# A change to a kernel

A Trainium2 kernel in raw Bass. Each change is traced through the code before it is run; then its result is given, and at the end why.

## The inputs

From the reference program:

~~~python
kernel_name = 'mk_prb_d1_jaxref_r8_b86ce2'
_drawn_inputs = setup_inputs
def setup_inputs(seed: int=0):
    np.random.seed(seed)
    _w = jnp.asarray
    def _L0_attn_setup():
        import jax, jax.numpy as jnp
        import numpy as np
        LN_EPS = 1e-05
        DENOM_EPS = 1e-06
        NUM_HEADS = 16
        def _layer_norm(x, gamma, beta):
            mu = jnp.mean(x, axis=-1, keepdims=True)
            var = jnp.mean(jnp.square(x - mu), axis=-1, keepdims=True)
            return (x - mu) * jax.lax.rsqrt(var + LN_EPS) * gamma + beta
        key = jax.random.key(seed)
        k1, k2, k3 = jax.random.split(key, 3)
        B, L, D = (4, 512, 128)
        x = jax.random.normal(k1, (B, L, D), dtype=jnp.float32)
        gamma = jnp.ones((D,), dtype=jnp.float32)
        beta = jnp.zeros((D,), dtype=jnp.float32)
        Wqkv = jax.random.normal(k2, (D, 3 * D), dtype=jnp.float32) / np.sqrt(D)
        Wout = jax.random.normal(k3, (D, D), dtype=jnp.float32) / np.sqrt(D)
        return {'x': x, 'gamma': gamma, 'beta': beta, 'Wqkv': Wqkv, 'Wout': Wout}
    _L0_attn_in = _L0_attn_setup()
    def _L0_ffn_setup():
        import jax, jax.numpy as jnp
        import numpy as np
        B, C, D = (2, 256, 128)
        I = 256
        E, K = (8, 2)
        CF = 1.25
        key = jax.random.key(seed)
        k1, k2, k3, k4 = jax.random.split(key, 4)
        scale = 0.02
        return {'hidden_states': jax.random.normal(k1, (B, C, D), jnp.float32), 'Wg': jax.random.normal(k2, (E, D), jnp.float32) * scale, 'W1': jax.random.normal(k3, (E, D, 2 * I), jnp.float32) * scale, 'W2': jax.random.normal(k4, (E, I, D), jnp.float32) * scale}
    _L0_ffn_in = _L0_ffn_setup()
    _d = {'L0_attn_x': _L0_attn_in['x'], 'L0_attn_gamma': _L0_attn_in['gamma'], 'L0_attn_beta': _L0_attn_in['beta'], 'L0_attn_Wqkv': _L0_attn_in['Wqkv'], 'L0_attn_Wout': _L0_attn_in['Wout'], 'L0_ffn_Wg': _L0_ffn_in['Wg'], 'L0_ffn_W1': _L0_ffn_in['W1'], 'L0_ffn_W2': _L0_ffn_in['W2']}
    _x0 = _d['L0_attn_x']
    _d['L0_attn_x'] = jax.random.normal(jax.random.fold_in(jax.random.key(seed), 1), (2, 1024, 128), dtype=_x0.dtype)
    del _x0
    return _d
def setup_inputs(seed=0):
    import zlib
    import numpy as np
    out = dict(_drawn_inputs(seed))
    spreads = {'L0_attn_gamma': (1.0, 0.6), 'L0_attn_beta': (0.0, 0.492)}
    factors = {'L0_ffn_Wg': 8.0, 'L0_ffn_W1': 8.0, 'L0_ffn_W2': 8.0}
    for name, (base, spread) in spreads.items():
        noise = np.random.default_rng([zlib.crc32(name.encode()), seed]).standard_normal(out[name].shape)
        drawn = base * np.exp(spread * noise) if base else spread * noise
        out[name] = jnp.asarray(drawn.astype(out[name].dtype))
    for name, factor in factors.items():
        out[name] = (out[name] * factor).astype(out[name].dtype)
    return out
~~~

## The kernel

This version passes the check below. Parts that the changes do not touch are left out, as marked.

~~~python
from contextlib import ExitStack
import concourse.bass as bass
from concourse import mybir
F32 = mybir.dt.float32
F32R = mybir.dt.float32r
F16 = mybir.dt.float16
BF16 = mybir.dt.bfloat16
I32 = mybir.dt.int32
ALU = mybir.AluOpType
ACT = mybir.ActivationFunctionType
AX = mybir.AxisListType
P = 128
LN_EPS = 1e-5
DENOM_EPS = 1e-6
HEADS = 16
TOP_K = 2
CAPACITY_FACTOR = 1.25
GROUP = 4
DENSE = 1
EARLY = 2
KV_LAG = 6
QUERIES_AT = {5: 0, 7: 1}
RESULTS_AT = 2
CHUNKS = ((0, 4), (4, 16))
BUSY = (0, 0, 0, 0)
W1_IN_QKV = {4: 1}
LOW_X_IN_QKV = {0: 2, 2: 3}
LOW_IN_QKV = {6: 1}
W1_IN_STEP = {(0, 1): 2, (2, 1): 3, (4, 0): 4, (6, 0): 5, (8, 0): 6, (10, 0): 7}
LOW_IN_STEP = {(1, 1): 2, (3, 1): 3, (5, 1): 4, (7, 1): 5, (9, 1): 6, (11, 1): 7}
SUMS_IN_STEP = {(1, 1): (("dense", 0),), (2, 1): (("first", 0), ("kept", 1)), (4, 1): (("first", 1), ("kept", 3)), (6, 1): (("first", 2), ("kept", 5)),
                (8, 1): (("first", 3), ("kept", 7)), (10, 1): (("early", 0),), (12, 1): (("early", 1),),
                (14, 1): (("choice", 0),), (15, 1): (("choice", 1), ("dense", 15))}
DROPPED = 16384.0
FIRST_PARTS = ((0, 2), (2, 3))
PARTS = ((0, 3), (3, 2))
LAST = 2
TOKEN, RANKS, GATES, ROW = 128, 129, 131, 136
def moe_attention_block(nc, x, gamma, beta, wqkv, wout, wg_t, w1, w2, out):
    B, L, D = x.shape
    N = B * L
    E, _, F2 = w1.shape
    F = F2 // 2
    T = N // P
    G = T // GROUP
    TB = L // P
    CAP = int(N * TOP_K * CAPACITY_FACTOR / E)
    ST = CAP // P
    R = E - DENSE
    RT = R * ST
    HD = D // HEADS
    FC = F // P
    QKV = 3 * D
    KVW = D + HEADS
    assert D == P and CAP % P == 0 and sum(n for _, n in PARTS) == ST == sum(n for _, n in FIRST_PARTS)
    assert N <= 2048 and FC == 2
    assert CHUNKS[-1][1] == T and all(t % GROUP == 0 for chunk in CHUNKS for t in chunk)
    assert TOKEN == D and DENSE == 1
    routed_steps = [(e, j0, nj) for e in range(DENSE, E) for j0, nj in (FIRST_PARTS if e == DENSE else PARTS)]
    all_token_steps = [(e, g * GROUP, GROUP, None) for e in range(DENSE) for g in range(G)]
    steps = [all_token_steps[EARLY]] + [(e, j0, nj, r) for r, (e, j0, nj) in enumerate(routed_steps)] \
        + all_token_steps[EARLY + 1:]
    S = len(steps)
    step_of_routed = [s for s in range(S) if steps[s][3] is not None]
    assert step_of_routed == list(range(1, S - 1))
    U = T // 2
    pieces = []
    for u in range(U + 2):
        pieces += ([("numerators", u)] if u < U else []) \
            + ([("transposes", u - 1)] if 0 <= u - 1 < U else []) \
            + ([("projection", u - 2)] if u >= 2 else [])
    pe_pieces = [("numerators", 0), ("numerators", 1)]
    for u in range(U + 2):
        pe_pieces += ([("numerators", u + 2)] if u + 2 < U else []) \
            + ([("transposes", u - 1)] if 0 <= u - 1 < U else []) \
            + ([("projection", u - 2)] if u >= 2 else [])
    sum_tiles, sums_with = [], {}
    def note_sum(name, tiles):
        sum_tiles.append(tiles)
        sums_with[name] = len(sum_tiles)
    for kind, u in pieces:
        if kind == "projection" and u % 2 == 0:
            note_sum((kind, u), (2 * u, 2 * u + 1))
    for s in range(S):
        for c in range(FC):
            for kind, i in SUMS_IN_STEP.get((s, c), ()):
# ... lines 87 to 90 left out
                elif kind == "choice":
                    for g in range(G):
                        note_sum((kind, i, g), tuple(range(g * GROUP, (g + 1) * GROUP)))
                else:
                    for j in range(GROUP):
                        note_sum((kind, i), ((all_token_steps if kind == "early" else steps)[i][1] + j,))
    for i in range(LAST):
        for g in range(G):
            note_sum(("last", i, g), tuple(range(g * GROUP, (g + 1) * GROUP)))
    def earlier_sum(index, tiles):
        return max([i + 1 for i in range(index) if set(sum_tiles[i]) & set(tiles)], default=0)
    def by_partition(ap):
        return ap.rearrange("b l d -> (b l) d").rearrange("(g p j) d -> p g j d", p=P, j=GROUP)
    x_tiles = by_partition(x)
    out_tiles = by_partition(out)
    x_slots = nc.dram_tensor("x_slots", [R * CAP + TOP_K * N, ROW], F32).ap()
    x_slots_tiles = x_slots[0:R * CAP, :].rearrange("(r p j) w -> p r j w", p=P, j=ST)
    spare = nc.dram_tensor("spare", [P, ROW], F32).ap()
    y_rows = nc.dram_tensor("y_rows", [TOP_K * N + 2 * CAP, D], F32).ap()
    y_last = [nc.dram_tensor(f"y_last{i}", [TOP_K * N + 2 * CAP, D], F32).ap() for i in range(LAST)]
    y_rows_tiles = y_rows[0:TOP_K * N, :].rearrange("(k p t) d -> p k t d", p=P, t=T)
    y_last_tiles = [y[0:N, :].rearrange("(p t) d -> p t d", p=P) for y in y_last]
    with ExitStack() as ctx:
        def sb(name, shape, dt=F32):
            return ctx.enter_context(nc.sbuf_tensor(name, shape, dt))
        def sem(name):
            return ctx.enter_context(nc.semaphore(name))
        xs = sb("xs", [P, T, D])
        acc = xs
        xa = sb("xa", [P, T, ROW])
        xn = xa[:, :, 0:D]
        xT_hi = sb("xT_hi", [P, N], F32R)
        xT_lo = sb("xT_lo", [P, N], F32R)
        w1_raw = sb("w1_raw", [P, E, F2])
        w1_hi = sb("w1_hi", [P, E, F2], F32R)
        w1_lo = sb("w1_lo", [P, E, F2], F32R)
# ... lines 127 to 143 left out
        rank = sb("rank", [P, T, E])
        vacant = sb("vacant", [P, 2, ST, ROW])
        zeros = sb("zeros", [P, D])
        spare_i = sb("spare_i", [P, 1], I32)
# ... lines 148 to 173 left out
        no_slot = sb("no_slot", [P, TOP_K, T])
        gate_dense = sb("gate_dense", [P, T])
        gate_part = sb("gate_part", [P, T])
        gate_pair = sb("gate_pair", [P, RT, TOP_K])
        gate_slot = sb("gate_slot", [P, RT])
        choice_row = sb("choice_row", [P, RT])
        target_i = sb("target_i", [P, RT], I32)
        rows = sb("rows", [P, RT, ROW])
        xg_hi = [sb(f"xg_hi{i}", [P, 3 * P], F32R) for i in range(2)]
        xg_lo = [sb(f"xg_lo{i}", [P, 3 * P], F32R) for i in range(2)]
        y_early = sb("y_early", [P, EARLY, GROUP * P])
        gelu = [sb(f"gelu{i}", [P, GROUP * P]) for i in range(2)]
        hid = [sb(f"hid{i}", [P, FC, GROUP * P]) for i in range(2)]
        pre = sb("pre", [P, T, 2 * D])
        wqkv_g, beta_cols = (pre[:, 0:2, :].rearrange("p t n -> p (t n)")[:, a:b] for a, b in ((0, QKV), (QKV, QKV + P)))
        xT = pre[:, T // 2:T, :].rearrange("p t n -> p (t n)")
        val = sb("val", [P, T, D + 2])
        expo = sb("expo", [P, T, 2 * D])
        qT = sb("qT", [P, N])
        state = [sb(f"state{b}", [P, KVW]) for b in range(B)]
        den = [sb(f"den{i}", [P, 2, HEADS]) for i in range(4)]
        den_inv = [sb(f"den_inv{i}", [P, 2, HEADS]) for i in range(2)]
        att = [sb(f"att{i}", [P, 2, D]) for i in range(2)]
        v_bias = [att[b][:, 0, :] for b in range(B)]
        attT = [sb(f"attT{i}", [P, 2 * P]) for i in range(2)]
        fetched = expo[:, :, :].rearrange("p (k h) c -> p k (h c)", k=2).rearrange("p k (t d) -> p k t d", d=D)
        fetched_last = (pre[:, 0:T // 2, :].rearrange("p t (h d) -> p (t h) d", d=D),
                        qT[:, :].rearrange("p (t d) -> p t d", d=D))
        bank_x = [ctx.enter_context(nc.psum_tensor(f"bank_x{i}", [P, 512], F32)) for i in range(2)]
        bank_h = [ctx.enter_context(nc.psum_tensor(f"bank_h{i}", [P, 512], F32)) for i in range(4)]
        bank_y = ctx.enter_context(nc.psum_tensor("bank_y", [P, 512], F32))
        bank_a = ctx.enter_context(nc.psum_tensor("bank_a", [P, 512], F32))
        logit_bank = [bank[:, 384:384 + (t1 - t0) * E].rearrange("p (t e) -> p t e", e=E)
                      for bank, (t0, t1) in zip((bank_y, bank_a), CHUNKS)]
        before_bank = [bank[:, 0:(t1 - t0) * E].rearrange("p (t e) -> p t e", e=E)
                       for bank, (t0, t1) in zip((bank_h[3], bank_y), CHUNKS)]
        numerator_bank = (bank_h[0], bank_h[1], bank_y, bank_a)
        kv_bank = (bank_y, bank_a)
        projection_bank = (bank_h[2], bank_h[3])
        down_bank = (bank_y, bank_a)
        x_in = [sem(f"x_in{g}") for g in range(G)]
        small_in = sem("small_in")
        w1_in = [sem(f"w1_in{i}") for i in range(E // 2)]
        w2_in = [sem(f"w2_in{i}") for i in range(2)]
        vacant_stored = sem("vacant_stored")
        zeros_stored = sem("zeros_stored")
        rows_out = sem("rows_out")
        rows_in = [sem(f"rows_in{e}") for e in range(R)]
        y_stored = [sem(f"y_stored{i}") for i in range(2)]
        y_last_stored = [sem(f"y_last_stored{i}") for i in range(LAST)]
        fetched_in = [[sem(f"fetched_in{k}_{g}") for g in range(G)] for k in range(TOP_K)]
        last_in = [[sem(f"last_in{i}_{g}") for g in range(G)] for i in range(LAST)]
        out_stored = sem("out_stored")
        busy_ready = sem("busy_ready")
        ident_ready = sem("ident_ready")
        vacant_ready = sem("vacant_ready")
        spare_stored = sem("spare_stored")
        zeros_ready = sem("zeros_ready")
        const_ready = sem("const_ready")
        pool_step = sem("pool_step")
        dve_step = sem("dve_step")
        eps_ready = sem("eps_ready")
        mv_ready = sem("mv_ready")
        std1_ready = sem("std1_ready")
        nmi_ready = sem("nmi_ready")
        xn_ready = sem("xn_ready")
        xn_act_ready = sem("xn_act_ready")
        xT_raw = sem("xT_raw")
        xT_hi_ready = sem("xT_hi_ready")
        xT_late_ready = sem("xT_late_ready")
        xT_ready = sem("xT_ready")
        beta_ready = sem("beta_ready")
        wqkv_hi_ready = sem("wqkv_hi_ready")
        wqkv_ready = sem("wqkv_ready")
        logits_ready = sem("logits_ready")
        w1_hi_ready = sem("w1_hi_ready")
        w1_lo_ready = sem("w1_lo_ready")
        gap_ready = sem("gap_ready")
        gap_exp_ready = sem("gap_exp_ready")
        assigned_ready = sem("assigned_ready")
        before_ready = sem("before_ready")
        slots_ready = sem("slots_ready")
        kept_ready = sem("kept_ready")
        gates_ready = sem("gates_ready")
        bias_raw = sem("bias_raw")
        bias_ready = sem("bias_ready")
        std_both_ready = sem("std_both_ready")
        qkv_raw = sem("qkv_raw")
        pre_ready = sem("pre_ready")
        val_ready = sem("val_ready")
        exp_ready = sem("exp_ready")
        qk_ready = sem("qk_ready")
        kv_added = sem("kv_added")
        qT_raw = sem("qT_raw")
        qT_ready = sem("qT_ready")
        state_ready = sem("state_ready")
        att_raw = sem("att_raw")
        den_ready = sem("den_ready")
        att_ready = sem("att_ready")
        attT_raw = sem("attT_raw")
        attT_ready = sem("attT_ready")
        proj_raw = sem("proj_raw")
        proj_kept = sem("proj_kept")
        early_up = sem("early_up")
        early_gelu = sem("early_gelu")
        early_hid = sem("early_hid")
        early_down = sem("early_down")
        early_y = sem("early_y")
        xg_raw = sem("xg_raw")
        xg_hi_ready = sem("xg_hi_ready")
        xg_lo_ready = sem("xg_lo_ready")
        gate_ready = sem("gate_ready")
        target_ready = sem("target_ready")
        up_done = sem("up_done")
        gelu_ready = sem("gelu_ready")
        hid_ready = sem("hid_ready")
        down_done = sem("down_done")
        y_evac = sem("y_evac")
        acc_added = sem("acc_added")
        block = ctx.enter_context(nc.Block())
        @block.sync
        def _(sp):
            for g in range(G):
                sp.dma_start(xs[:, g * GROUP:(g + 1) * GROUP, :],
                             x_tiles[:, g, :, :]).then_inc(x_in[g], 16)
            def load_w1(i):
                sp.dma_start(w1_raw[:, 2 * i:2 * i + 2, :],
                             w1[2 * i:2 * i + 2].rearrange("e p n -> p e n")).then_inc(w1_in[i], 16)
            load_w1(0)
            sp.wait_ge(vacant_ready, 2)
            for r in range(R):
                sp.dma_start(x_slots_tiles[:, r, :, :], vacant[:, r % 2, :, :]).then_inc(vacant_stored, 16)
            sp.dma_start(w2_sb[:, 0:2, :, :],
                         w2[0:2].rearrange("e (c p) d -> p e c d", p=P)).then_inc(w2_in[0], 16)
            for i in range(1, E // 2):
                load_w1(i)
            sp.dma_start(w2_sb[:, 2:E, :, :],
                         w2[2:E].rearrange("e (c p) d -> p e c d", p=P)).then_inc(w2_in[1], 16)
            sp.wait_ge(zeros_ready, 1)
            for k in range(TOP_K):
                sp.dma_start(y_rows_tiles[:, k, :, :],
                             zeros[:, :].unsqueeze(1).broadcast_to((P, T, D))).then_inc(zeros_stored, 16)
            for i in range(LAST):
                sp.dma_start(y_last_tiles[i][:, :, :],
                             zeros[:, :].unsqueeze(1).broadcast_to((P, T, D))).then_inc(zeros_stored, 16)
            sp.wait_ge(rows_out, 16 * TOP_K * T)
            for r in range(R):
                sp.dma_start(rows[:, r * ST:(r + 1) * ST, :], x_slots_tiles[:, r, :, :]).then_inc(rows_in[r], 16)
            for i in range(2):
                sp.wait_ge(y_stored[i], 16 * ST * len(range(i, R - LAST, 2)))
            for k in range(TOP_K):
                for g in range(G):
                    sp.dma_start(fetched[:, k, g * GROUP:(g + 1) * GROUP, :],
                                 y_rows_tiles[:, k, g * GROUP:(g + 1) * GROUP, :]).then_inc(fetched_in[k][g], 16)
            for i in range(LAST):
                sp.wait_ge(y_last_stored[i], 16 * ST)
                for g in range(G):
                    sp.dma_start(fetched_last[i + 2 - LAST][:, g * GROUP:(g + 1) * GROUP, :],
                                 y_last_tiles[i][:, g * GROUP:(g + 1) * GROUP, :]).then_inc(last_in[i][g], 16)
            for g in range(G):
                sp.wait_ge(acc_added, sums_with["last", LAST - 1, g])
                sp.dma_start(out_tiles[:, g, :, :],
                             acc[:, g * GROUP:(g + 1) * GROUP, :]).then_inc(out_stored, 16)
            sp.wait_ge(out_stored, 16 * G)
        @block.gpsimd
        def _(pool):
            count = [0]
            def link(ins):
                count[0] += 1
                ins.then_inc(pool_step, 1)
                pool.wait_ge(pool_step, count[0])
            link(nc.gpsimd.memset(ident[:], 0.0))
            nc.gpsimd.affine_select(out=ident[:], in_=ident[:], compare_op=ALU.not_equal, fill=1.0,
                                    base=0, pattern=[[-1, P]], channel_multiplier=1).then_inc(ident_ready, 1)
            link(nc.gpsimd.memset(vacant[:], 0.0))
            for i in range(2):
                nc.gpsimd.iota(vacant[:, i, :, TOKEN:TOKEN + 1], pattern=[[P, ST], [0, 1]], base=TOP_K * N + i * CAP,
                               channel_multiplier=1, allow_small_or_imprecise_dtypes=True).then_inc(vacant_ready, 1)
            link(nc.gpsimd.iota(spare_i[:], pattern=[[0, 1]], base=0, channel_multiplier=1))
            link(nc.gpsimd.memset(xa[:, :, D:ROW], 0.0))
            nc.gpsimd.iota(xa[:, :, TOKEN:TOKEN + 1], pattern=[[1, T], [0, 1]], base=0,
                           channel_multiplier=T, allow_small_or_imprecise_dtypes=True)
            nc.gpsimd.memset(zeros[:], 0.0).then_inc(zeros_ready, 1)
            link(nc.gpsimd.memset(earlier[:], 1.0))
            nc.gpsimd.affine_select(out=earlier[:], in_=earlier[:], compare_op=ALU.is_gt, fill=0.0,
                                    base=0, pattern=[[1, P]], channel_multiplier=-1)
            nc.gpsimd.memset(ones_bf[:], 1.0)
            link(nc.gpsimd.memset(same[:], 0.0))
            nc.gpsimd.affine_select(out=same[:], in_=same[:], compare_op=ALU.not_equal, fill=1.0,
                                    base=0, pattern=[[-1, P]], channel_multiplier=1)
            nc.gpsimd.iota(rank[:], pattern=[[0, T], [-1, E]], base=E, channel_multiplier=0,
                           allow_small_or_imprecise_dtypes=True)
            nc.gpsimd.iota(no_slot[:], pattern=[[N, TOP_K], [P, T]], base=R * CAP, channel_multiplier=1,
                           allow_small_or_imprecise_dtypes=True)
            link(nc.gpsimd.memset(first_slot[:], DROPPED))
            nc.gpsimd.iota(first_slot[:, :, DENSE:E], pattern=[[0, T], [CAP, R]], base=0,
                           channel_multiplier=0, allow_small_or_imprecise_dtypes=True).then_inc(const_ready, 1)
            link(nc.gpsimd.memset(head_cols[:], 1.0))
            link(nc.gpsimd.affine_select(out=head_cols[:], in_=head_cols[:], compare_op=ALU.is_ge, fill=0.0,
                                         base=0, pattern=[[-HD, HEADS]], channel_multiplier=1))
            link(nc.gpsimd.affine_select(out=head_cols[:], in_=head_cols[:], compare_op=ALU.is_ge, fill=0.0,
                                         base=HD - 1, pattern=[[HD, HEADS]], channel_multiplier=-1))
# ... lines 376 to 382 left out
            for h, (t0, t1) in enumerate(CHUNKS):
# ... lines 384 to 386 left out
                for k in range(TOP_K):
                    for t in range(t0, t1):
                        nc.gpsimd.indirect_dma_start(
                            x_slots, bass.IndirectOffsetOnAxis(ap=slot_i[:, k, t:t + 1], axis=0), xa[:, t, :], None,
                        ).then_inc(rows_out, 16)
            pool.wait_ge(zeros_stored, 16 * (TOP_K + LAST))
            for r in range(R):
                last = r - (R - LAST)
                if 2 <= r and last < 0:
                    pool.wait_ge(y_stored[r % 2], 16 * ST * (r // 2))
                pool.wait_ge(target_ready, r + 1)
                for n in range(r * ST, (r + 1) * ST):
                    pool.wait_ge(y_evac, n + 1)
                    nc.gpsimd.indirect_dma_start(
                        y_rows if last < 0 else y_last[last],
                        bass.IndirectOffsetOnAxis(ap=target_i[:, n:n + 1], axis=0), rows[:, n, 0:D], None,
                    ).then_inc(y_stored[r % 2] if last < 0 else y_last_stored[last], 16)
        @block.scalar
        def _(act):
            act.dma_start(wqkv_sb[:, :], wqkv).then_inc(small_in, 16)
            act.dma_start(wg_sb[:, :], wg_t).then_inc(small_in, 16)
            act.dma_start(gamma_sb[:, :], gamma).then_inc(small_in, 16)
            act.dma_start(beta_sb[:, :], beta).then_inc(small_in, 16)
            act.dma_start(wout_sb[:, :], wout).then_inc(small_in, 16)
            def root(g0, g1):
                act.wait_ge(mv_ready, g1)
                nc.scalar.activation(std1[:, g0 * GROUP:g1 * GROUP], mv[:, g0 * GROUP:g1 * GROUP, 1],
                                     ACT.Sqrt, bias=eps[:, 0:1]).then_inc(std1_ready, g1 - g0)
            def normalise(g):
                act.wait_ge(nmi_ready, g + 1)
                for t in range(g * GROUP + (2 if g < 2 else 0), (g + 1) * GROUP):
                    ins = nc.scalar.activation(xn[:, t, :], xs[:, t, :], ACT.Identity, scale=inv1[:, t:t + 1],
                                               bias=nmi[:, t:t + 1])
                ins.then_inc(xn_act_ready, 1)
            def transposed(g):
                act.wait_ge(xT_raw, g + 1)
                nc.scalar.activation(xT[:, g * 512:(g + 1) * 512], bank_x[g % 2][:, :],
                                     ACT.Copy).then_inc(xT_ready, 1)
            def upper_transposed(g):
                act.wait_ge(xT_ready, g + 1)
                nc.scalar.activation(xT_hi[:, g * 512:(g + 1) * 512], xT[:, g * 512:(g + 1) * 512],
                                     ACT.Copy).then_inc(xT_hi_ready, 1)
            def upper_w1(e):
                act.wait_ge(w1_in[e // 2], 16)
                nc.scalar.activation(w1_hi[:, e, :], w1_raw[:, e, :], ACT.Copy).then_inc(w1_hi_ready, 1)
            act.wait_ge(eps_ready, 1)
            nc.scalar.activation(unused[:, 0:1], eps[:, :], ACT.Sqrt)
            def early_gelus(i, c):
                act.wait_ge(early_up, FC * i + c + 1)
                if i >= 1:
                    act.wait_ge(early_hid, FC * (i - 1) + c + 1)
                nc.scalar.activation(gelu[c][:, :], bank_h[2 * c][:, :], ACT.Gelu).then_inc(early_gelu, 1)
            def gap_power(h):
                t0, t1 = CHUNKS[h]
                act.wait_ge(gap_ready, h + 1)
                nc.scalar.activation(gap_exp[:, t0:t1], gap[:, t0:t1], ACT.Exp).then_inc(gap_exp_ready, 1)
            root(0, 1)
            normalise(0)
            root(1, 2)
            transposed(0)
            normalise(1)
            upper_w1(0)
            root(2, G)
            nc.scalar.activation(std_both[:, :], mv[:, :, 1], ACT.Sqrt, bias=eps_squared[:, 0:1],
                                 scale=1.0 + LN_EPS).then_inc(std_both_ready, 1)
            nc.scalar.activation(unused[:, 1:2], eps[:, :], ACT.Exp)
            transposed(1)
            gap_power(0)
            normalise(2)
            normalise(3)
            transposed(2)
            upper_transposed(0)
            transposed(3)
            upper_transposed(1)
            early_gelus(0, 0)
            act.wait_ge(small_in, 16 * 5)
            nc.scalar.activation(wqkv_g, wqkv_sb[:, :], ACT.Copy, scale=gamma_sb[:, 0:1])
            early_gelus(0, 1)
            gap_power(1)
            nc.scalar.activation(wqkv_hi[:, :], wqkv_sb[:, :], ACT.Copy, scale=gamma_sb[:, 0:1]).then_inc(wqkv_hi_ready, 1)
            act.wait_ge(bias_raw, 1)
            nc.scalar.activation(bias[:, 0:2 * D], bank_x[1][:, 0:2 * D], ACT.Copy, bias=1.0)
            nc.scalar.activation(bias[:, 2 * D:QKV], bank_x[1][:, 2 * D:QKV], ACT.Copy).then_inc(bias_ready, 1)
            upper_transposed(2)
            nc.scalar.activation(unused[:, 2:3], eps[:, :], ACT.Gelu)
            early_gelus(1, 0)
# ... lines 473 to 475 left out
            def scaled_values(t):
                nc.scalar.activation(val[:, t, 0:D], bank_h[t % 4][:, 2 * D:QKV], ACT.Copy,
                                     scale=inv2[:, t:t + 1]).then_inc(val_ready, 1)
            def early_evacuate(i):
                act.wait_ge(early_down, i + 1)
                nc.scalar.activation(y_early[:, i, :], bank_x[i][:, :], ACT.Copy).then_inc(early_y, 1)
            def queries_transposed(g):
                act.wait_ge(qT_raw, g + 1)
                nc.scalar.activation(qT[:, g * 512:(g + 1) * 512], bank_x[g % 2][:, :],
                                     ACT.Copy).then_inc(qT_ready, 1)
            def attention_piece(kind, u):
                if kind == "numerators":
                    act.wait_ge(att_raw, u + 1)
                    if u >= 4:
                        act.wait_ge(att_ready, u - 3)
                    both = numerator_bank[u % 4][:, 0:2 * KVW].rearrange("p (t c) -> p t c", t=2)
                    nc.scalar.activation(den[u % 4][:, :, :], both[:, :, D:KVW], ACT.Copy,
                                         bias=DENOM_EPS).then_inc(den_ready, 1)
                elif kind == "transposes":
                    act.wait_ge(attT_raw, u + 1)
                    if u >= 2:
                        act.wait_ge(proj_raw, u - 1)
                    nc.scalar.activation(attT[u % 2][:, :], bank_x[1][:, 0:2 * P],
                                         ACT.Copy).then_inc(attT_ready, 1)
                elif u % 2 == 1:
                    act.wait_ge(proj_raw, u + 1)
                    nc.scalar.activation(val[:, 2 * u:2 * u + 2, 0:D],
                                         projection_bank[1][:, 0:2 * D].rearrange("p (t d) -> p t d", t=2),
                                         ACT.Copy).then_inc(proj_kept, 1)
# ... lines 505 to 517 left out
                    queries_transposed(QUERIES_AT[u])
            queries_transposed(G - 2)
            attention_piece("numerators", 0)
            queries_transposed(G - 1)
            def split_rows(s):
                r = steps[s][3]
                cols = steps[s][2] * P
                act.wait_ge(xg_raw, r + 1)
                if r >= 2:
                    act.wait_ge(up_done, FC * (step_of_routed[r - 2] + 1))
                nc.scalar.activation(xg_hi[r % 2][:, 0:cols], bank_x[0][:, 0:cols],
                                     ACT.Copy).then_inc(xg_hi_ready, 1)
            def evacuate(s):
                e, j0, nj, _ = steps[s]
                act.wait_ge(gate_ready, e - DENSE + 1)
                act.wait_ge(down_done, s + 1)
                for j in range(nj):
                    n = (e - DENSE) * ST + j0 + j
                    nc.scalar.activation(rows[:, n, 0:D], down_bank[s % 2][:, j * D:(j + 1) * D], ACT.Copy,
                                         scale=gate_slot[:, n:n + 1]).then_inc(y_evac, 1)
            for piece in pieces[1:]:
                attention_piece(*piece)
            nc.scalar.activation(unused[:, 2:3], eps[:, :], ACT.Gelu)
            for s in range(S):
                cols = steps[s][2] * P
                if s == S - 1:
                    evacuate(s - 1)
                for c in range(FC):
                    i = FC * s + c
                    act.wait_ge(up_done, i + 1)
                    if i >= 2:
                        act.wait_ge(hid_ready, i - 1)
                    nc.scalar.activation(gelu[i % 2][:, 0:cols], bank_h[2 * c][:, 0:cols],
                                         ACT.Gelu).then_inc(gelu_ready, 1)
                    if (s, c) in W1_IN_STEP:
                        upper_w1(W1_IN_STEP[s, c])
                    if s == 2 and c == 0:
                        evacuate(1)
                    if c == (1 if s == 0 else 0) and s + 1 < S and steps[s + 1][3] is not None:
                        split_rows(s + 1)
                if 3 <= s < S - 1:
                    evacuate(s - 1)
        @block.vector
        def _(dve):
            count = [0]
            def link(ins):
                count[0] += 1
                ins.then_inc(dve_step, 1)
                dve.wait_ge(dve_step, count[0])
            nc.vector.memset(busy[:], 0.0).then_inc(busy_ready, 1)
            nc.vector.memset(eps_squared[:], LN_EPS * LN_EPS)
            nc.vector.memset(eps[:], LN_EPS).then_inc(eps_ready, 1)
            nc.vector.memset(minus_one[:], -1.0)
            nc.vector.memset(val[:, :, D:D + 2], 1.0)
            def sums_of_squares(g):
                dve.wait_ge(x_in[g], 16)
                for t in range(g * GROUP, (g + 1) * GROUP):
                    ins = nc.vector.bn_stats(stats[:, t, :], xs[:, t, :])
                link(ins)
            def moments(g):
                for t in range(g * GROUP, (g + 1) * GROUP):
                    ins = nc.vector.bn_aggr(mv[:, t, :], stats[:, t, :])
                ins.then_inc(mv_ready, 1)
            def inverse(g0, g1):
                t0, t1 = g0 * GROUP, g1 * GROUP
                dve.wait_ge(std1_ready, g1)
                link(nc.vector.reciprocal(inv1[:, t0:t1], std1[:, t0:t1]))
                nc.vector.scalar_tensor_tensor(nmi[:, t0:t1], mv[:, t0:t1, 0], -1.0, inv1[:, t0:t1],
                                               ALU.mult, ALU.mult).then_inc(nmi_ready, g1 - g0)
            def normalise(g):
                for t in range(g * GROUP, g * GROUP + 2):
                    ins = nc.vector.tensor_scalar(xn[:, t, :], xs[:, t, :], mv[:, t, 0:1], inv1[:, t:t + 1],
                                                  ALU.subtract, ALU.mult)
                ins.then_inc(xn_ready, 1)
            sums_of_squares(0)
            moments(0)
            sums_of_squares(1)
            inverse(0, 1)
            normalise(0)
            moments(1)
            sums_of_squares(2)
            inverse(1, 2)
            normalise(1)
            moments(2)
            sums_of_squares(3)
            moments(3)
            def of_chunk(ap, h):
                return ap[:, CHUNKS[h][0]:CHUNKS[h][1]]
            def over_experts(ap, h):
                return ap.unsqueeze(2).broadcast_to((P, CHUNKS[h][1] - CHUNKS[h][0], E))
# ... lines 608 to 628 left out
            def gates(h):
                first, second = of_chunk(xa, h)[:, :, GATES], of_chunk(xa, h)[:, :, GATES + 1]
                dve.wait_ge(gap_exp_ready, h + 1)
                link(nc.vector.tensor_scalar(of_chunk(gate_sum, h), of_chunk(gap_exp, h), 1.0, None, ALU.add))
                link(nc.vector.reciprocal(first, of_chunk(gate_sum, h)))
                nc.vector.tensor_tensor(second, first, of_chunk(gap_exp, h), ALU.mult).then_inc(gates_ready, 1)
# ... lines 635 to 649 left out
            def lower_transposed(g):
                dve.wait_ge(xT_hi_ready, g + 1)
                nc.vector.tensor_tensor(xT_lo[:, g * 512:(g + 1) * 512], xT[:, g * 512:(g + 1) * 512],
                                        xT_hi[:, g * 512:(g + 1) * 512].bitcast(F32),
                                        ALU.subtract).then_inc(xT_late_ready, 1)
            def lower_w1(e):
                dve.wait_ge(w1_hi_ready, e + 1)
                nc.vector.tensor_tensor(w1_lo[:, e, :], w1_raw[:, e, :], w1_hi[:, e, :].bitcast(F32),
                                        ALU.subtract).then_inc(w1_lo_ready, 1)
            def early_hidden(i, c):
                dve.wait_ge(early_gelu, FC * i + c + 1)
                nc.vector.tensor_tensor(hid[i % 2][:, c, :], gelu[c][:, :], bank_h[2 * c + 1][:, :],
                                        ALU.mult).then_inc(early_hid, 1)
# ... lines 663 to 685 left out
            def queries_keys(t):
                dve.wait_ge(qkv_raw, t + 1)
                nc.vector.scalar_tensor_tensor(pre[:, t, :], bank_h[t % 4][:, 0:2 * D], inv2[:, t:t + 1],
                                               bias[:, 0:2 * D], ALU.mult, ALU.add).then_inc(pre_ready, 1)
            def state_of(b):
                dve.wait_ge(const_ready, 2)
                dve.wait_ge(kv_added, b + 1)
                kv = kv_bank[b][:, 0:D + 2]
                link(nc.vector.tensor_scalar(v_bias[b], bias[:, 2 * D:QKV], kv[:, D:D + 1], None, ALU.mult))
                link(nc.vector.tensor_tensor(v_bias[b], v_bias[b], kv[:, 0:D], ALU.add))
                nc.vector.tensor_tensor(state[b][:, 0:D], v_bias[b], head_block[:, :], ALU.mult)
                nc.vector.tensor_scalar(state[b][:, D:KVW], head_cols[:, :], kv[:, D:D + 1], None,
                                        ALU.mult).then_inc(state_ready, 1)
            def elu(u):
                dve.wait_ge(exp_ready, u + 1)
                nc.vector.scalar_tensor_tensor(pre[:, 2 * u:2 * u + 2, :], expo[:, 2 * u:2 * u + 2, :], 1.0,
                                               pre[:, 2 * u:2 * u + 2, :], ALU.min, ALU.max).then_inc(qk_ready, 1)
# ... lines 703 to 715 left out
            def before_sum(tiles):
                if earlier_sum(sums[0], tiles):
                    dve.wait_ge(acc_added, earlier_sum(sums[0], tiles))
                sums[0] += 1
            def add_rows(name, g, arrived, came):
                group = slice(g * GROUP, (g + 1) * GROUP)
                dve.wait_ge(arrived, 16)
                before_sum(tuple(range(g * GROUP, (g + 1) * GROUP)))
                nc.vector.tensor_tensor(acc[:, group, :], acc[:, group, :], came[:, group, :],
                                        ALU.add).then_inc(acc_added, 1)
            def attention_piece(kind, u):
                if kind == "numerators":
                    dve.wait_ge(den_ready, u + 1)
                    both = numerator_bank[u % 4][:, 0:2 * KVW].rearrange("p (t c) -> p t c", t=2)
                    link(nc.vector.reciprocal(den_inv[u % 2][:, :, :], den[u % 4][:, :, :]))
                    if u >= 2:
                        dve.wait_ge(attT_raw, u - 1)
                    nc.vector.tensor_tensor(
                        att[u % 2][:, :, :].rearrange("p t (h c) -> p t h c", h=HEADS),
                        both[:, :, 0:D].rearrange("p t (h c) -> p t h c", h=HEADS),
                        den_inv[u % 2][:, :, :].unsqueeze(3).broadcast_to((P, 2, HEADS, HD)), ALU.mult).then_inc(att_ready, 1)
                elif kind == "projection" and u % 2 == 0:
                    dve.wait_ge(proj_raw, u + 1)
                    before_sum((2 * u, 2 * u + 1))
                    nc.vector.tensor_tensor(acc[:, 2 * u:2 * u + 2, :], acc[:, 2 * u:2 * u + 2, :],
                                            projection_bank[u % 2][:, 0:2 * D].rearrange("p (t d) -> p t d", t=2),
                                            ALU.add).then_inc(acc_added, 1)
            def add_kept(u):
                dve.wait_ge(proj_kept, (u + 1) // 2)
                before_sum((2 * u, 2 * u + 1))
                nc.vector.tensor_tensor(acc[:, 2 * u:2 * u + 2, :], acc[:, 2 * u:2 * u + 2, :],
                                        val[:, 2 * u:2 * u + 2, 0:D], ALU.add).then_inc(acc_added, 1)
            def add_first(g):
                group = slice(g * GROUP, (g + 1) * GROUP)
                dve.wait_ge(xn_act_ready, g + 1)
                before_sum(tuple(range(g * GROUP, (g + 1) * GROUP)))
                nc.vector.tensor_tensor(acc[:, group, :], acc[:, group, :], xn[:, group, :],
                                        ALU.add).then_inc(acc_added, 1)
            def dense_gates():
                link(nc.vector.tensor_tensor(gate_dense[:, :], chosen[:, 0, :, 0], xa[:, :, GATES], ALU.mult))
                link(nc.vector.tensor_tensor(gate_part[:, :], chosen[:, 1, :, 0], xa[:, :, GATES + 1], ALU.mult))
                link(nc.vector.tensor_tensor(gate_dense[:, :], gate_dense[:, :], gate_part[:, :], ALU.add))
                link(nc.vector.tensor_tensor(gate_dense[:, :], gate_dense[:, :], kept[:, :], ALU.mult))
            def add_early(i):
                _, t0, nt, _ = all_token_steps[i]
                dve.wait_ge(early_y, i + 1)
                for j in range(nt):
                    before_sum((t0 + j,))
                    nc.vector.scalar_tensor_tensor(
                        acc[:, t0 + j, :], y_early[:, i, j * D:(j + 1) * D], gate_dense[:, t0 + j:t0 + j + 1],
                        acc[:, t0 + j, :], ALU.mult, ALU.add).then_inc(acc_added, 1)
            def split_rows(s):
                r = steps[s][3]
                cols = steps[s][2] * P
                dve.wait_ge(xg_hi_ready, r + 1)
                nc.vector.tensor_tensor(xg_lo[r % 2][:, 0:cols], bank_x[0][:, 0:cols],
                                        xg_hi[r % 2][:, 0:cols].bitcast(F32),
                                        ALU.subtract).then_inc(xg_lo_ready, 1)
            def slot_targets(e):
                tiles = slice((e - DENSE) * ST, (e - DENSE + 1) * ST)
                if e < E - LAST:
                    link(nc.vector.tensor_scalar(choice_row[:, tiles], rows[:, tiles, RANKS + 1], float(E - e), float(N),
                                                 ALU.is_equal, ALU.mult))
                    ins = nc.vector.tensor_tensor(target_i[:, tiles], choice_row[:, tiles], rows[:, tiles, TOKEN], ALU.add)
                else:
                    ins = nc.vector.tensor_copy(target_i[:, tiles], rows[:, tiles, TOKEN])
                ins.then_inc(target_ready, 1)
            def slot_gates(e):
                first = (e - DENSE) * ST
                dve.wait_ge(rows_in[e - DENSE], 16)
                link(nc.vector.scalar_tensor_tensor(
                    gate_pair[:, first:first + ST, :], rows[:, first:first + ST, RANKS:RANKS + TOP_K], float(E - e),
                    rows[:, first:first + ST, GATES:GATES + TOP_K], ALU.is_equal, ALU.mult))
                nc.vector.tensor_reduce(gate_slot[:, first:first + ST], gate_pair[:, first:first + ST, :],
                                        AX.X, ALU.add).then_inc(gate_ready, 1)
            def add_dense(s):
                _, t0, nt, _ = steps[s]
                dve.wait_ge(down_done, s + 1)
                for j in range(nt):
                    before_sum((t0 + j,))
                    nc.vector.scalar_tensor_tensor(
                        acc[:, t0 + j, :], down_bank[s % 2][:, j * D:(j + 1) * D],
                        gate_dense[:, t0 + j:t0 + j + 1], acc[:, t0 + j, :], ALU.mult, ALU.add).then_inc(acc_added, 1)
            attention_piece(*pieces[0])
            state_of(1)
            for piece in pieces[1:]:
                attention_piece(*piece)
            for s in range(S):
                cols = steps[s][2] * P
                for c in range(FC):
# ... lines 806 to 809 left out
                    nc.vector.tensor_tensor(hid[s % 2][:, c, 0:cols], gelu[i % 2][:, 0:cols],
                                            bank_h[2 * c + 1][:, 0:cols], ALU.mult).then_inc(hid_ready, 1)
                    if c == (1 if s == 0 else 0) and s + 1 < S and steps[s + 1][3] is not None:
                        split_rows(s + 1)
                        if steps[s + 1][1] == 0:
# ... lines 815 to 818 left out
                    for kind, n in SUMS_IN_STEP.get((s, c), ()):
# ... lines 820 to 825 left out
                        elif kind == "dense":
                            if n == 0:
                                dense_gates()
                            add_dense(n)
                        else:
                            for g in range(G):
                                add_rows(("choice", n, g), g, fetched_in[n][g], fetched[:, n, :, :])
            for i in range(LAST):
                for g in range(G):
                    add_rows(("last", i, g), g, last_in[i][g], fetched_last[i + 2 - LAST])
        @block.tensor
        def _(pe):
            def product(dst, halves):
                (a_hi, a_lo), (b_hi, b_lo) = halves
                nc.tensor.matmul(dst, a_lo, b_hi, start=True, stop=False)
                nc.tensor.matmul(dst, a_hi, b_lo, start=False, stop=False)
                return nc.tensor.matmul(dst, a_hi, b_hi, start=False, stop=True)
            def x_halves(t):
                return xT_hi[:, t * P:(t + 1) * P], xT_lo[:, t * P:(t + 1) * P]
# ... lines 845 to 854 left out
            def logits_group(g):
                pe.wait_ge(xT_ready, g + 1)
                h = [t0 <= g * GROUP < t1 for t0, t1 in CHUNKS].index(True)
                t0, t1 = CHUNKS[h]
                for t in range(g * GROUP, (g + 1) * GROUP):
                    ins = nc.tensor.matmul(logit_bank[h][:, t - t0, :], xT[:, t * P:(t + 1) * P], wg_sb[:, :],
                                           start=True, stop=True)
                if (g + 1) * GROUP == t1:
                    ins.then_inc(logits_ready, 1)
# ... lines 864 to 884 left out
            def stay_busy(n):
                for _ in range(n):
                    nc.tensor.matmul(bank_h[2][:, :], busy[:, 0:P], busy[:, :], start=True, stop=True)
# ... lines 888 to 898 left out
            def wait_halves(g):
                pe.wait_ge(xT_late_ready, g + 1)
            def qkv_tile(t):
                wait_halves(t // GROUP)
                if t >= 4:
                    pe.wait_ge(val_ready, t - 3)
                elif t % 2 == 0:
                    pe.wait_ge(early_gelu, FC + t // 2 + 1)
                    pe.wait_ge(early_hid, FC + t // 2 + 1)
                product(bank_h[t % 4][:, 0:QKV], (x_halves(t), (wqkv_hi[:, :], wqkv_lo[:, :]))).then_inc(qkv_raw, 1)
# ... lines 909 to 963 left out
            def queries(g):
                if g >= 2:
                    pe.wait_ge(qT_ready, g - 1)
                else:
                    pe.wait_ge(early_y, EARLY)
                for j in range(GROUP):
# ... lines 970 to 981 left out
            def attention_piece(kind, u):
                if kind == "numerators":
                    if u == 0:
                        pe.wait_ge(state_ready, 1)
                        pe.wait_ge(val_ready, T)
                    elif u == 3:
                        pe.wait_ge(state_ready, 2)
                    pe.wait_ge(qT_ready, u // 2 + 1)
                    if u >= 4:
                        pe.wait_ge(att_ready, u - 3)
                    for i in range(2):
                        t = 2 * u + i
                        ins = nc.tensor.matmul(numerator_bank[u % 4][:, i * KVW:(i + 1) * KVW], qT[:, t * P:(t + 1) * P],
                                               state[t // TB][:, :], start=True, stop=True)
                    ins.then_inc(att_raw, 1)
                elif kind == "transposes":
                    pe.wait_ge(att_ready, u + 1)
                    if u >= 1:
                        pe.wait_ge(attT_ready, u)
                    else:
                        pe.wait_ge(qT_ready, G)
                    for i in range(2):
                        ins = nc.tensor.transpose(bank_x[1][:, i * P:(i + 1) * P], att[u % 2][:, i, :], ident[:, :])
                    ins.then_inc(attT_raw, 1)
                else:
                    pe.wait_ge(attT_ready, u + 1)
                    if u >= 2 and u % 2 == 0:
                        pe.wait_ge(acc_added, sums_with["projection", u - 2])
                    elif u >= 2:
                        pe.wait_ge(proj_kept, (u - 1) // 2)
                    else:
                        pe.wait_ge(val_ready, T)
                    for i in range(2):
                        ins = nc.tensor.matmul(projection_bank[u % 2][:, i * D:(i + 1) * D], attT[u % 2][:, i * P:(i + 1) * P],
                                               wout_sb[:, :], start=True, stop=True)
                    ins.then_inc(proj_raw, 1)
# ... lines 1018 to 1023 left out
            def transpose_slots(s):
                e, j0, nj, r = steps[s]
                if j0 == 0:
                    pe.wait_ge(rows_in[e - DENSE], 16)
                if r >= 1:
                    pe.wait_ge(xg_lo_ready, r)
                else:
                    pe.wait_ge(qT_ready, G)
                for j in range(nj):
                    n = (e - DENSE) * ST + j0 + j
                    ins = nc.tensor.transpose(bank_x[0][:, j * P:(j + 1) * P], rows[:, n, 0:D], ident[:, :])
                ins.then_inc(xg_raw, 1)
            def up(s):
                e, j0, nj, r = steps[s]
                cols = nj * P
                if r is None:
                    right = xT_hi[:, j0 * P:j0 * P + cols], xT_lo[:, j0 * P:j0 * P + cols]
                else:
                    pe.wait_ge(xg_lo_ready, r + 1)
                    right = xg_hi[r % 2][:, 0:cols], xg_lo[r % 2][:, 0:cols]
                if e >= 1:
                    pe.wait_ge(w1_lo_ready, e + 1)
                for c in range(FC):
                    if c == 1 and s >= 1 and s + 1 < S and steps[s + 1][3] is not None:
                        if s == 2:
                            down(1)
                        transpose_slots(s + 1)
                    if s >= 1:
                        pe.wait_ge(gelu_ready, FC * (s - 1) + c + 1)
                        pe.wait_ge(hid_ready, FC * (s - 1) + c + 1)
                    elif c == 0:
                        pe.wait_ge(att_ready, U)
                    elif c == 1:
                        pe.wait_ge(acc_added, sums_with["projection", U - 2])
                        pe.wait_ge(proj_kept, U // 2)
                    for i, first in enumerate((c * P, F + c * P)):
                        left = w1_hi[:, e, first:first + P], w1_lo[:, e, first:first + P]
                        ins = product(bank_h[2 * c + i][:, 0:cols], (left, right))
                        if i == 1:
                            ins.then_inc(up_done, 1)
            def down(s):
                e, _, nj, _ = steps[s]
                pe.wait_ge(hid_ready, FC * (s + 1))
                if s >= 3:
                    pe.wait_ge(y_evac, (steps[s - 2][0] - DENSE) * ST + steps[s - 2][1] + steps[s - 2][2])
                elif s == 2:
                    pe.wait_ge(acc_added, sums_with["dense", 0])
                else:
                    pe.wait_ge(att_ready, U)
                pe.wait_ge(w2_in[min(e // 2, 1)], 16)
                for j in range(nj):
                    for c in range(FC):
                        ins = nc.tensor.matmul(down_bank[s % 2][:, j * D:(j + 1) * D], hid[s % 2][:, c, j * P:(j + 1) * P],
                                               w2_sb[:, e, c, :], start=(c == 0), stop=(c == FC - 1))
                ins.then_inc(down_done, 1)
            for piece in pe_pieces[2:]:
                attention_piece(*piece)
            up(0)
            transpose_slots(1)
            down(0)
            for s in range(1, S):
                if s == S - 1:
                    down(s - 1)
                up(s)
                if 3 <= s < S - 1:
                    down(s - 1)
            down(S - 1)
def kernel(L0_attn_x, L0_attn_gamma, L0_attn_beta, L0_attn_Wqkv, L0_attn_Wout, L0_ffn_Wg, L0_ffn_W1, L0_ffn_W2):
    import numpy as np
    import concourse.bacc as bacc
    from concourse.bass_utils import run_bass_kernel_spmd
    laid_out = {
        "x": L0_attn_x,
        "gamma": np.asarray(L0_attn_gamma).reshape(-1, 1),
        "beta": np.asarray(L0_attn_beta).reshape(-1, 1),
        "wqkv": L0_attn_Wqkv,
        "wout": L0_attn_Wout,
        "wg_t": np.asarray(L0_ffn_Wg).T,
        "w1": L0_ffn_W1,
        "w2": L0_ffn_W2,
    }
    nc = bacc.Bacc("TRN2", target_bir_lowering=False, num_devices=1)
    arrays, args = {}, []
    for name, a in laid_out.items():
        a = np.ascontiguousarray(a)
        arrays[f"in_{name}"] = a
        args.append(nc.dram_tensor(f"in_{name}", a.shape, mybir.dt.from_np(a.dtype), kind="ExternalInput").ap())
    shape = np.asarray(L0_attn_x).shape
    args.append(nc.dram_tensor("out_block", shape, F32, kind="ExternalOutput").ap())
    moe_attention_block(nc, *args)
    r = run_bass_kernel_spmd(nc, [arrays], core_ids=[0])
    return r.results[0]["out_block"]
~~~

## The check

Each version is built for the chip and then run in the instruction-level simulator with its race detector on. The run must end, and the outputs must be finite and agree with the reference within bounds. A version can fail by a data race, a semaphore race, a deadlock, NaN or inf, wrong values, a read of memory that it has not written, or a refusal by the build. The simulator fills memory that was never written with NaN and refuses most reads of bytes that still belong to an earlier tile.

## Change 1, to the kernel above

~~~diff
--- before.py
+++ after.py
@@ -213,6 +213,7 @@
         down_bank = (bank_y, bank_a)
         x_in = [sem(f"x_in{g}") for g in range(G)]
         small_in = sem("small_in")
+        w1_first_in = sem("w1_first_in")
         w1_in = [sem(f"w1_in{i}") for i in range(E // 2)]
         w2_in = [sem(f"w2_in{i}") for i in range(2)]
         vacant_stored = sem("vacant_stored")
@@ -299,12 +300,13 @@
             def load_w1(i):
                 sp.dma_start(w1_raw[:, 2 * i:2 * i + 2, :],
                              w1[2 * i:2 * i + 2].rearrange("e p n -> p e n")).then_inc(w1_in[i], 16)
-            load_w1(0)
+            sp.dma_start(w1_raw[:, 0, :], w1[0]).then_inc(w1_first_in, 16)
             sp.wait_ge(vacant_ready, 2)
             for r in range(R):
                 sp.dma_start(x_slots_tiles[:, r, :, :], vacant[:, r % 2, :, :]).then_inc(vacant_stored, 16)
             sp.dma_start(w2_sb[:, 0:2, :, :],
                          w2[0:2].rearrange("e (c p) d -> p e c d", p=P)).then_inc(w2_in[0], 16)
+            sp.dma_start(w1_raw[:, 1, :], w1[1]).then_inc(w1_in[0], 16)
             for i in range(1, E // 2):
                 load_w1(i)
             sp.dma_start(w2_sb[:, 2:E, :, :],
@@ -327,10 +329,10 @@
                                  y_rows_tiles[:, k, g * GROUP:(g + 1) * GROUP, :]).then_inc(fetched_in[k][g], 16)
             for i in range(LAST):
                 sp.wait_ge(y_last_stored[i], 16 * ST)
-                for g in range(G):
+                for g in range(0, G, 2 if i == LAST - 1 else 1):
                     sp.dma_start(fetched_last[i + 2 - LAST][:, g * GROUP:(g + 1) * GROUP, :],
                                  y_last_tiles[i][:, g * GROUP:(g + 1) * GROUP, :]).then_inc(last_in[i][g], 16)
-            for g in range(G):
+            for g in range(0, G, 2):
                 sp.wait_ge(acc_added, sums_with["last", LAST - 1, g])
                 sp.dma_start(out_tiles[:, g, :, :],
                              acc[:, g * GROUP:(g + 1) * GROUP, :]).then_inc(out_stored, 16)
@@ -427,7 +429,7 @@
                 nc.scalar.activation(xT_hi[:, g * 512:(g + 1) * 512], xT[:, g * 512:(g + 1) * 512],
                                      ACT.Copy).then_inc(xT_hi_ready, 1)
             def upper_w1(e):
-                act.wait_ge(w1_in[e // 2], 16)
+                act.wait_ge(w1_in[e // 2] if e else w1_first_in, 16)
                 nc.scalar.activation(w1_hi[:, e, :], w1_raw[:, e, :], ACT.Copy).then_inc(w1_hi_ready, 1)
             act.wait_ge(eps_ready, 1)
             nc.scalar.activation(unused[:, 0:1], eps[:, :], ACT.Sqrt)
@@ -557,6 +559,13 @@
                         split_rows(s + 1)
                 if 3 <= s < S - 1:
                     evacuate(s - 1)
+            act.wait_ge(y_last_stored[LAST - 1], 16 * ST)
+            for g in range(1, G, 2):
+                act.dma_start(fetched_last[1][:, g * GROUP:(g + 1) * GROUP, :],
+                              y_last_tiles[LAST - 1][:, g * GROUP:(g + 1) * GROUP, :]).then_inc(last_in[LAST - 1][g], 16)
+            for g in range(1, G, 2):
+                act.wait_ge(acc_added, sums_with["last", LAST - 1, g])
+                act.dma_start(out_tiles[:, g, :, :], acc[:, g * GROUP:(g + 1) * GROUP, :]).then_inc(out_stored, 16)
         @block.vector
         def _(dve):
             count = [0]
@@ -1079,8 +1088,8 @@
             for piece in pe_pieces[2:]:
                 attention_piece(*piece)
             up(0)
+            down(0)
             transpose_slots(1)
-            down(0)
             for s in range(1, S):
                 if s == S - 1:
                     down(s - 1)
~~~

### Trace

1. The hunks in order.
   - Hunk 1 adds the semaphore `w1_first_in`.
   - Hunk 2 (SP) replaces `load_w1(0)`, one transfer for experts 0 and 1, with `w1_raw[:, 0, :]` on `w1_first_in`, and later `w1_raw[:, 1, :]` on `w1_in[0]`.
   - Hunk 3 (SP) limits the fetch of the last `y_last` to groups 0 and 2, and the output stores to groups 0 and 2.
   - Hunk 4 (ACT) makes `upper_w1(0)` wait on `w1_first_in`.
   - Hunk 5 (ACT) adds, at the end of its program, the fetches of groups 1 and 3 into `fetched_last[1]` (the bytes of `qT`) and the output stores of groups 1 and 3.
   - Hunk 6 (PE) puts `down(0)` before `transpose_slots(1)`; it touches `bank_y`, `bank_x[0]`, `down_done` and `xg_raw`.

2. Sizes used below: N = 2048, T = 16, G = 4, E = 8, CAP = 2048·2·1.25/8 = 640, ST = 5, R = 7, U = 8, LAST = 2, FC = 2. Growth in SBUF and PSUM is zero. The named semaphores number a little over a hundred with the new one, against the 256 on the core, of which some are reserved.

3. Hunks 1, 2 and 4: is each half of the first pair written before it is read? `w1[0]` has shape [128, 512] and so has `w1_raw[:, 0, :]`; `w1[1]` likewise. `upper_w1(0)` evaluates `w1_in[e // 2] if e else w1_first_in`, so it waits for 16 on `w1_first_in`, which has exactly one DMA. `upper_w1(1)` waits for `w1_in[0]` at 16; that semaphore now has only the expert 1 transfer, so 16 means that row has landed. For e = 2 and 3 the semaphore is `w1_in[1]`, from `load_w1(1)`, since the loop still runs from 1 to 3.

4. Does some other reader depend on the old meaning of `w1_in[0]`, covering both experts? `lower_w1(e)` reads `w1_raw[:, e, :]` after `dve.wait_ge(w1_hi_ready, e + 1)`. ACT increments `w1_hi_ready` in the order e = 0, 1, 2 and so on, so count 1 follows `w1_first_in` and count 2 follows `w1_in[0]`. PE's printed use is of `w1_hi` and `w1_lo` behind `w1_lo_ready`. `early_product` is among the parts left out, and no guess is made about it; the printed readers are covered.

5. Does the later issue of expert 1 stall something that SP itself needs? Before it SP waits only for `vacant_ready` at 2, from two iotas that Pool runs near its start with no wait on SP. The transfers ahead of it carry no further SP wait. ACT may meet `upper_w1(1)` a little later, but SP never depends on that point before issuing. No cycle arises.

6. Hunk 6: is everything that `down(0)` needs produced without `transpose_slots(1)`? `down(0)` waits for `hid_ready` at 2, `att_ready` at 8 and `w2_in[0]` at 16. The first needs DVE at s = 0, c = 0 and 1.
   - ACT at s = 0: c = 0 waits `up_done` 1 and issues the gelu; i = 0, so no `hid_ready` wait. c = 1 waits `up_done` 2 and issues the gelu, then `upper_w1(2)`, and only then `split_rows(1)`, which waits `xg_raw` 1.
   - DVE at s = 0: the `hid` multiply for c = 1 with `.then_inc(hid_ready, 1)` stands before `split_rows(1)`, because of `c == (1 if s == 0 else 0)`. Lines 806 to 809 are left out.

   Thus both `hid_ready` increments come before either engine stops for `xg_raw`. PE then runs `down(0)`, goes on to the transposes, raises `xg_raw` to 1, and ACT and DVE continue. The possible deadlock closes on that condition, `1 if s == 0`.

7. Did `down(0)` lean on waits inside `transpose_slots(1)`, namely `rows_in[0]` and `qT_ready` at 4? It reads `hid[0]` and `w2_sb`, and writes `bank_y`. `bank_y` was `numerator_bank[2]` for u = 2 and 6. Its readers are ACT's `den` copy and DVE's `att` multiply. DVE waits `den_ready, u + 1` before raising `att_ready`, so `att_ready` at 8 puts both reads of u = 6 in the past. The kv and before banks are read by DVE earlier still: `state_of(0)` stands in unprinted text, but PE's wait on `state_ready` at u = 0, and at u = 3 for the second, orders those. No collision in the sense of the Trainium skill's PSUM page, which demands that engines be kept apart per bank and quadrant, is found.

8. And does `transpose_slots(1)`, now after `down(0)`, lose anything? It writes `bank_x[0]`, whose last reader is ACT's `queries_transposed`; `qT_ready` at 4 is still waited for inside it, with r = 0. Later consumers: `add_dense(0)` at (1, 1) waits `down_done` 1; `down(1)` is inside `up(2)`, and raises `down_done` to 2. The order of `down_done` increments (0, 1, 2, …) is unchanged, so those counts keep their meaning. `down(2)` waits on `sums_with["dense", 0]`, which depends on `down(0)`, already issued.

9. Hunks 3 and 5, the split fetch. For i = 0, `range(0, 4, 1)` gives SP all four groups; for i = 1 the step is 2, so 0 and 2. ACT takes `range(1, 4, 2)`, 1 and 3. Every `last_in[1][g]` receives one increment of 16, and DVE waits 16 on each. `fetched_last[i + 2 - LAST]` for i = 1 is index 1, the same view ACT writes with `fetched_last[1]`. The slices are [P, 4, 128] on both sides, disjoint between the queues.

10. Is ACT's fetch ordered after the scatters and zero fill of `y_last[1]`? `act.wait_ge(y_last_stored[LAST - 1], 16 * ST)` needs 80, and Pool issues exactly five scatters of 16 there (r = 6), so all must have landed. Pool passed `zeros_stored` at 64 before its first scatter, so the zeros are also in place. The DMA page's warning about intermediate counts does not bite, since 80 is the full total.

11. Is the overwrite of `qT` ordered after its readers? PE reads `qT` in the numerators, all before `up(0)`. The scatters behind the 80 waited `y_evac` for r = 6, which ACT raised after `down_done` from PE, issued after those numerators. ACT's own earlier writes of `qT` were consumed through `qT_ready` by that same PE work. Closed by `pool.wait_ge(y_evac, n + 1)`.

12. Could ACT's new waits hold back something it must still do? They come after the whole `for s in range(S)` loop. The last routed `evacuate` runs at the head of s = S − 1, and the final step is dense, added by DVE. So every gelu and every `y_evac` is issued earlier. ACT's two fetches precede its `acc_added` waits, and SP's precede its own; DVE alternates groups 0 (SP), 1 (ACT), 2 (SP), 3 (ACT), and no queue holds an unissued fetch behind a sum.

13. The output: ACT waits `sums_with["last", 1, g]` for 1 and 3, SP for 0 and 2; `acc_added` comes from DVE alone, in program order, and the strict FIFO keeps it so. `out_stored` gets two increments from each queue, 64 in total, and SP waits for 64. Could different increments meet that wait? It needs all four, so no subset can. That same wait covers ACT's stores at the end of the run. HWDGE from ACT is legal, as its opening loads show.

14. Forecast: the riskiest new access is ACT's DMA into `qT`, closed by the wait for 80 on `y_last_stored[1]`; the riskiest reordering is `down(0)`, closed by the `hid_ready` increments standing before `split_rows(1)`. No fault is found in the printed lines, so a pass is expected.

Verdict before the run: it passes the check (chance of passing: 92 in 100).

### Result

The version passed the check.

## Why change 1 passed

A near version failed with a semaphore race:

~~~text
SemaphoreRace: Activation (I-426) waits for semaphore $105 w1_in0 >= 16, which can be met by SP (I-56) (incremented it to 16) and also by SP (I-66) (incremented it to 32): on hardware the wait may pass after either.
~~~

From that version to this one:

~~~diff
--- before.py
+++ after.py
@@ -214,4 +214,5 @@
         x_in = [sem(f"x_in{g}") for g in range(G)]
         small_in = sem("small_in")
+        w1_first_in = sem("w1_first_in")
         w1_in = [sem(f"w1_in{i}") for i in range(E // 2)]
         w2_in = [sem(f"w2_in{i}") for i in range(2)]
@@ -300,7 +301,5 @@
                 sp.dma_start(w1_raw[:, 2 * i:2 * i + 2, :],
                              w1[2 * i:2 * i + 2].rearrange("e p n -> p e n")).then_inc(w1_in[i], 16)
-            def load_w1_of(e):
-                sp.dma_start(w1_raw[:, e, :], w1[e]).then_inc(w1_in[e // 2], 16)
-            load_w1_of(0)
+            sp.dma_start(w1_raw[:, 0, :], w1[0]).then_inc(w1_first_in, 16)
             sp.wait_ge(vacant_ready, 2)
             for r in range(R):
@@ -308,5 +307,5 @@
             sp.dma_start(w2_sb[:, 0:2, :, :],
                          w2[0:2].rearrange("e (c p) d -> p e c d", p=P)).then_inc(w2_in[0], 16)
-            load_w1_of(1)
+            sp.dma_start(w1_raw[:, 1, :], w1[1]).then_inc(w1_in[0], 16)
             for i in range(1, E // 2):
                 load_w1(i)
@@ -431,5 +430,5 @@
                                      ACT.Copy).then_inc(xT_hi_ready, 1)
             def upper_w1(e):
-                act.wait_ge(w1_in[e // 2], 32 if e == 1 else 16)
+                act.wait_ge(w1_in[e // 2] if e else w1_first_in, 16)
                 nc.scalar.activation(w1_hi[:, e, :], w1_raw[:, e, :], ACT.Copy).then_inc(w1_hi_ready, 1)
             act.wait_ge(eps_ready, 1)
@@ -1090,6 +1089,6 @@
                 attention_piece(*piece)
             up(0)
+            down(0)
             transpose_slots(1)
-            down(0)
             for s in range(1, S):
                 if s == S - 1:
~~~

The change splits expert pair 0 into two transfers issued far apart, and its easiest break is their completion count. The passing version gives each transfer its own semaphore: `w1_raw[:, 0, :]` increments `w1_first_in`, `w1_raw[:, 1, :]` increments `w1_in[0]`, and ACT waits `act.wait_ge(w1_in[e // 2] if e else w1_first_in, 16)`. Each wait for 16 then has one transfer that can meet it.

The near version sent both through `load_w1_of` to `w1_in[e // 2]`, that is `w1_in[0]`, and waited `32 if e == 1 else 16`. The message names ACT's wait for `w1_in0 >= 16`, met by SP's I-56 (to 16) and I-66 (to 32). Those are the two transfers, and the 16 is the expert 0 wait; nothing ordered the second increment after that wait or after the first increment.

The rule comes from the message. The Trainium skill's DMA page supports it: with two DMAs in flight on one semaphore, early completions of the later one can fill the count before the earlier has landed. Whether the near version would do so on a chip is not run.

The other edits hold: `c == (1 if s == 0 else 0)` puts both `hid_ready` increments before the engines wait for the transposes, and ACT's late fetch waits for all 80 of `y_last_stored[1]`.

The trace in hindsight. The forecast was right. Step 3 decided it: it found that `w1_first_in` "has exactly one DMA" and that `w1_in[0]` now carries only expert 1. That is the property the near version lacked, though step 14 ranked ACT's transfer into `qT` and the moved `down(0)` as riskier.

Step 4 overstates one point: `up` waits for `w1_lo_ready` only `if e >= 1`, so PE's reads of expert 0's `w1_hi` and `w1_lo` in `up(0)` have no such wait in the printed lines. The recount gives 109 named semaphores, `w1_first_in` included, 80 for five scatters, 64 for the zero fills and 64 for the four output stores.

Step 4 left `early_product` open and step 7 leaned on the unprinted call of `state_of(0)`. The simulator pass settles both for the checker only.

To carry over. When one DMA is split into parts that are waited for separately, check that every part has its own semaphore, or that each later part's increment is ordered after the earlier part's wait or increment. A wait for 16 on a semaphore that a later part can raise to 32, with nothing ordering that increment after the wait or after the earlier part's increment, is a race.
